# A full two-layer graph-attention kernel in raw Bass: five hand-synchronised engine programs, two batches in flight

A Trainium2 kernel in raw Bass, reviewed for correctness before it was run.

## The reference

~~~python
import numpy as np
import jax
import jax.numpy as jnp
def _softmax(x, axis=-1):
    return jax.nn.softmax(x, axis=axis)
def _gelu(x):
    return jax.nn.gelu(x, approximate=True)
def _silu(x):
    return jax.nn.silu(x)
def _sigmoid(x):
    return jax.nn.sigmoid(x)
def _layernorm(x, axis=-1, eps=1e-05):
    m = jnp.mean(x, axis=axis, keepdims=True)
    v = jnp.var(x, axis=axis, keepdims=True)
    return (x - m) / jnp.sqrt(v + eps)
def _scatter_add(tgt, idx, src, axis=0):
    return tgt.at[idx].add(src)
def _segment_sum(src, seg, n):
    return jax.ops.segment_sum(src, seg, n)
kernel_name = 'mk_adj_preln_d2_adj_r2_5a6507'
def setup_inputs(seed: int=0):
    np.random.seed(seed)
    _w = jnp.asarray
    def _rec_inputs():
        import jax
        import jax.numpy as jnp
        _gk = jax.random.key(seed)
        x = -0.0005207 + 1.001 * jax.random.normal(jax.random.fold_in(_gk, 1), (16, 512, 256), jnp.float32)
        _a = jax.random.bernoulli(jax.random.fold_in(_gk, 2), 0.03125, (16, 512, 512))
        adj = _a.astype(jnp.int32)
        return (x, adj)
    x, adj = _rec_inputs()
    def _L0_gnn_setup():
        import jax, jax.numpy as jnp
        import numpy as np
        NEG_INF = -1e+30
        NEG_SLOPE = 0.2
        key = jax.random.key(seed)
        k1, k2, k3, k4, k5 = jax.random.split(key, 5)
        B, N, D, H = (2, 1024, 256, 8)
        k = D // H
        return {'x': jax.random.normal(k1, (B, N, D), dtype=jnp.float32), 'A': jax.random.randint(k2, (B, N, N), 0, 2, dtype=jnp.int32), 'W_proj': jax.random.normal(k3, (D, D), dtype=jnp.float32) * (1.0 / np.sqrt(D)), 'W_att': jax.random.normal(k4, (H, 2 * k), dtype=jnp.float32) * (1.0 / np.sqrt(2 * k)), 'b_att': jax.random.normal(k5, (H,), dtype=jnp.float32) * 0.01}
    _L0_gnn_all = _L0_gnn_setup()
    _L0_gnn_in = {k: v for k, v in _L0_gnn_all.items() if k in ('W_proj', 'W_att', 'b_att')}
    del _L0_gnn_all
    def _L1_gnn_setup():
        import jax, jax.numpy as jnp
        import numpy as np
        NEG_INF = -1000000000.0
        NEG_SLOPE = 0.2
        def gat_layer(x, mask, W, a_src, a_dst, bias, concat):
            B, N, _ = x.shape
            H, F = a_src.shape
            xl = (x @ W).reshape(B, N, H, F)
            asrc = jnp.einsum('bnhf,hf->bnh', xl, a_src)
            adst = jnp.einsum('bnhf,hf->bnh', xl, a_dst)
            e = jax.nn.leaky_relu(asrc[:, :, None, :] + adst[:, None, :, :], NEG_SLOPE)
            e = jnp.where(mask[..., None], e, NEG_INF)
            attn = jax.nn.softmax(e, axis=1)
            out = jnp.einsum('bsdh,bshf->bdhf', attn, xl)
            if concat:
                out = out.reshape(B, N, H * F)
            else:
                out = out.mean(axis=2)
            return out + bias
        key = jax.random.key(seed)
        ks = jax.random.split(key, 10)
        B, N, Din, Fh, H, Dout = (8, 512, 256, 128, 4, 256)
        s = 0.05
        return {'adj': jax.random.randint(ks[0], (B, N, N), 0, 2, dtype=jnp.int32), 'x': jax.random.normal(ks[1], (B, N, Din), dtype=jnp.float32), 'W1': jax.random.normal(ks[2], (Din, H * Fh), dtype=jnp.float32) * s, 'att_src1': jax.random.normal(ks[3], (H, Fh), dtype=jnp.float32) * s, 'att_dst1': jax.random.normal(ks[4], (H, Fh), dtype=jnp.float32) * s, 'b1': jax.random.normal(ks[5], (H * Fh,), dtype=jnp.float32) * s, 'W2': jax.random.normal(ks[6], (H * Fh, Dout), dtype=jnp.float32) * s, 'att_src2': jax.random.normal(ks[7], (1, Dout), dtype=jnp.float32) * s, 'att_dst2': jax.random.normal(ks[8], (1, Dout), dtype=jnp.float32) * s, 'b2': jax.random.normal(ks[9], (Dout,), dtype=jnp.float32) * s}
    _L1_gnn_all = _L1_gnn_setup()
    _L1_gnn_in = {k: v for k, v in _L1_gnn_all.items() if k in ('W1', 'att_src1', 'att_dst1', 'b1', 'W2', 'att_src2', 'att_dst2', 'b2')}
    del _L1_gnn_all
    return {'x': x, 'adj': adj, 'L0_gnn_W_proj': _L0_gnn_in['W_proj'], 'L0_gnn_W_att': _L0_gnn_in['W_att'], 'L0_gnn_b_att': _L0_gnn_in['b_att'], 'L1_gnn_W1': _L1_gnn_in['W1'], 'L1_gnn_att_src1': _L1_gnn_in['att_src1'], 'L1_gnn_att_dst1': _L1_gnn_in['att_dst1'], 'L1_gnn_b1': _L1_gnn_in['b1'], 'L1_gnn_W2': _L1_gnn_in['W2'], 'L1_gnn_att_src2': _L1_gnn_in['att_src2'], 'L1_gnn_att_dst2': _L1_gnn_in['att_dst2'], 'L1_gnn_b2': _L1_gnn_in['b2']}
def reference(x, adj, L0_gnn_W_proj, L0_gnn_W_att, L0_gnn_b_att, L1_gnn_W1, L1_gnn_att_src1, L1_gnn_att_dst1, L1_gnn_b1, L1_gnn_W2, L1_gnn_att_src2, L1_gnn_att_dst2, L1_gnn_b2):
    import jax
    import jax.numpy as jnp
    def _L0_gnn_ref(x, A, W_proj, W_att, b_att):
        import jax, jax.numpy as jnp
        import numpy as np
        NEG_INF = -1e+30
        NEG_SLOPE = 0.2
        B, N, _ = x.shape
        H, two_k = W_att.shape
        k = two_k // 2
        xp = jnp.einsum('bnd,do->bno', x, W_proj)
        xh = xp.reshape(B, N, H, k).transpose(0, 2, 1, 3)
        a_src = jnp.einsum('bhnk,hk->bhn', xh, W_att[:, :k])
        a_dst = jnp.einsum('bhnk,hk->bhn', xh, W_att[:, k:])
        scores = a_src[:, :, :, None] + a_dst[:, :, None, :] + b_att[None, :, None, None]
        scores = jax.nn.leaky_relu(scores, negative_slope=NEG_SLOPE)
        mask = (A > 0)[:, None, :, :]
        scores = jnp.where(mask, scores, NEG_INF)
        att = jax.nn.softmax(scores, axis=-1)
        out = jax.nn.relu(jnp.einsum('bhij,bhjk->bhik', att, xh))
        return out.transpose(0, 2, 1, 3).reshape(B, N, H * k)
    def _L1_gnn_ref(adj, x, W1, att_src1, att_dst1, b1, W2, att_src2, att_dst2, b2):
        import jax, jax.numpy as jnp
        import numpy as np
        NEG_INF = -1000000000.0
        NEG_SLOPE = 0.2
        def gat_layer(x, mask, W, a_src, a_dst, bias, concat):
            B, N, _ = x.shape
            H, F = a_src.shape
            xl = (x @ W).reshape(B, N, H, F)
            asrc = jnp.einsum('bnhf,hf->bnh', xl, a_src)
            adst = jnp.einsum('bnhf,hf->bnh', xl, a_dst)
            e = jax.nn.leaky_relu(asrc[:, :, None, :] + adst[:, None, :, :], NEG_SLOPE)
            e = jnp.where(mask[..., None], e, NEG_INF)
            attn = jax.nn.softmax(e, axis=1)
            out = jnp.einsum('bsdh,bshf->bdhf', attn, xl)
            if concat:
                out = out.reshape(B, N, H * F)
            else:
                out = out.mean(axis=2)
            return out + bias
        B, N, _ = adj.shape
        mask = (adj > 0) | jnp.eye(N, dtype=bool)[None]
        h = jax.nn.elu(gat_layer(x, mask, W1, att_src1, att_dst1, b1, concat=True))
        h = gat_layer(h, mask, W2, att_src2, att_dst2, b2, concat=False)
        return h
    h = jnp.maximum(_layernorm(x, axis=-1), 0.0)
    x = x + _L0_gnn_ref(h, adj, L0_gnn_W_proj, L0_gnn_W_att, L0_gnn_b_att)
    h = jnp.maximum(_layernorm(x, axis=-1), 0.0)
    x = x + _L1_gnn_ref(adj, h, L1_gnn_W1, L1_gnn_att_src1, L1_gnn_att_dst1, L1_gnn_b1, L1_gnn_W2, L1_gnn_att_src2, L1_gnn_att_dst2, L1_gnn_b2)
    return x
_drawn_inputs = setup_inputs
def setup_inputs(seed=0):
    import zlib
    import numpy as np
    out = dict(_drawn_inputs(seed))
    spreads = {}
    factors = {'L0_gnn_b_att': 64.0,
     'L1_gnn_att_src1': 6.59,
     'L1_gnn_att_dst1': 8.0,
     'L1_gnn_att_src2': 8.0,
     'L1_gnn_att_dst2': 22.726}
    for name, (base, spread) in spreads.items():
        noise = np.random.default_rng([zlib.crc32(name.encode()), seed]).standard_normal(out[name].shape)
        drawn = base * np.exp(spread * noise) if base else spread * noise
        out[name] = jnp.asarray(drawn.astype(out[name].dtype))
    for name, factor in factors.items():
        out[name] = (out[name] * factor).astype(out[name].dtype)
    return out
~~~

## The kernel

A first version; none has passed the check yet.

The kernel computes both pre-norm graph-attention blocks for 16 batches. It overlaps the second block of batch n with the first block of batch n+1 in one "joint" per step. Each attention weight exp(leaky_relu(a+d)) is factored as max(exp(0.8 d), exp(-0.8 a)) times per-row and per-column factors, so one VectorE instruction per 128-row block forms the masked weights and an extra value column yields the softmax denominator. Eight PSUM banks are shared through full/free counters, and every wait value is an affine function of the batch number, so the steady state runs inside `Fori`.

~~~python
from contextlib import ExitStack
import concourse.bass as bass
from concourse import mybir
ALU = mybir.AluOpType
ACT = mybir.ActivationFunctionType
AX_X = mybir.AxisListType.X
F32 = mybir.dt.float32
F32R = mybir.dt.float32r
BF16 = mybir.dt.bfloat16
I32 = mybir.dt.int32
P = 128
LO = 32
SLOPE = 0.2
EPS = 1e-5
LIFT = 60.0
TINY = 1e-37
class Signal:
    def __init__(self, sem, per_batch):
        self.sem, self.per_batch = sem, per_batch
    def after(self, n, k):
        return self.per_batch * n + k
class Bank:
    def __init__(self, tensor, full, free):
        self.t, self.full, self.free = tensor, full, free
def started(n, k=0):
    return not (isinstance(n, int) and n == 0 and k == 0)
def gnn_kernel(nc, x, adj, w_proj, w_att, b_att, w1, att_src1, att_dst1, b1, w2, att_src2, att_dst2, b2, out):
    B, N, D = x.shape
    H0, K2 = w_att.shape
    K0 = K2 // 2
    H1, F1 = att_src1.shape
    F2 = att_src2.shape[1]
    NB = N // P
    KB = D // P
    FB = H1 * F1 // P
    assert F1 == P and H0 * K0 == D and F2 == D and H0 % 4 == 0 and N == 512 and B % 2 == 0
    with ExitStack() as ctx:
        def sb(name, shape, dt=F32):
            return ctx.enter_context(nc.sbuf_tensor(name, shape, dt))
        def signal(name, per_batch=1):
            return Signal(ctx.enter_context(nc.semaphore(name)), per_batch)
        def bank(name, full, free):
            return Bank(ctx.enter_context(nc.psum_tensor(name, [P, 512], F32)),
                        signal(name + "_full", full), signal(name + "_free", free))
        a_m = bank("a_m", 4, 4)
        a_o = [bank("a_o0", 2, 4), bank("a_o1", 2, 4)]
        a_g = bank("a_g", 1 + H0, 1 + H0)
        b_m = bank("b_m", 3 + H1, 3 + H1)
        b_o = [bank("b_o0", 4, 8), bank("b_o1", 5, 9)]
        b_g = bank("b_g", H1 + 1, H1 + 1)
        WP = sb("WP", [P, KB, D])
        W1 = sb("W1", [P, KB, H1 * F1])
        W2 = sb("W2", [P, FB, F2])
        att0 = sb("att0", [P, H0, K2])
        att1 = sb("att1", [P, 2, H1, F1])
        att2 = sb("att2", [P, 2, F2])
        prod = sb("prod", [P, H1 * F1])
        rows_w = {"a": sb("rows_w0", [P, KB, LO + H0]), "b": sb("rows_w1", [P, KB, LO + H1]),
                  "c": sb("rows_w2", [P, FB, LO + 1])}
        batt = sb("batt", [H0, 1])
        b1c = sb("b1c", [P, H1])
        b2r = sb("b2r", [P, F2])
        ident = sb("ident", [P, P])
        identb = sb("identb", [P, P], BF16)
        pick32 = sb("pick32", [LO + H0, H0, P])
        pick = sb("pick", [LO + H0, H0, P], F32R)
        lift = sb("lift", [P, 1])
        one = sb("one", [P, 1])
        b1n = sb("b1n", [P, H1])
        power = sb("power", [P, NB])
        X = [sb(f"X{p}", [P, NB, D]) for p in range(2)]
        ADJ = sb("ADJ", [P, NB, N], I32)
        MASK = [sb(f"MASK{p}", [P, NB, N], BF16) for p in range(2)]
        MASKT = sb("MASKT", [P, NB, N], BF16)
        X1 = [sb(f"X1{p}", [P, NB, D]) for p in range(2)]
        X1B = sb("X1B", [P, NB, D])
        XM = sb("XM", [P, NB, D])
        T = sb("T", [P, H0 // 2, NB, 2 * K0])
        OUT = sb("OUT", [P, NB, F2])
        RM = sb("RM", [P, D])
        hsum = sb("hsum", [P, KB])
        none = sb("none", [P, NB])
        stats = {t: sb("stats_" + t, [P, NB, 6]) for t in "ab"}
        mv = {t: sb("mv_" + t, [P, NB, 5]) for t in "ab"}
        veps = {t: sb("veps_" + t, [P, NB]) for t in "ab"}
        rstd = {t: sb("rstd_" + t, [P, NB]) for t in "ab"}
        shift = {t: sb("shift_" + t, [P, NB]) for t in "ab"}
        Hn = {t: sb("H_" + t, [P, NB, D]) for t in "ab"}
        HT = {t: sb("HT_" + t, [P, KB, N]) for t in "ab"}
        GT = sb("GT", [P, FB, N])
        heads = {"a": H0, "b": H1, "c": 1}
        top = {t: sb("top_" + t, [LO + H0, 1]) for t in "abc"}
        atop = {t: sb("atop_" + t, [H0, 1]) for t in "abc"}
        top8 = {t: sb("top8_" + t, [LO + H0, 1]) for t in "abc"}
        top2 = {t: sb("top2_" + t, [LO + H0, 1]) for t in "abc"}
        top2lo = {t: sb("top2lo_" + t, [H0, 1]) for t in "abc"}
        Z = {t: sb("Z_" + t, [H0, N]) for t in "abc"}
        G = {t: sb("G_" + t, [H0, N]) for t in "abc"}
        GS = {t: sb("GS_" + t, [LO + heads[t], N], F32R) for t in "abc"}
        RT = {t: sb("RT_" + t, [P, N]) for t in "abc"}
        SC = {t: sb("SC_" + t, [P, NB, LO + heads[t]]) for t in "abc"}
        V0 = sb("V0", [P, NB, H0, K0 + 1])
        V1 = sb("V1", [P, NB, H1, F1 + 1])
        V2 = sb("V2", [P, NB, F2 + 1])
        GB = {t: [sb(f"GB_{t}{q}", [P, N]) for q in range(2)] for t in "ab"}
        W = {t: [sb(f"W_{t}{q}", [P, NB, N]) for q in range(2)] for t in "ab"}
        den = {t: sb("den_" + t, [P, 8]) for t in "ab"}
        rden = {t: sb("rden_" + t, [P, 8]) for t in "ab"}
        Y = sb("Y", [P, NB, F1])
        EX = sb("EX", [P, N])
        EM = sb("EM", [P, N])
        RL = sb("RL", [P, N])
        NR = sb("NR", [P, N])
        w_in = signal("w_in")
        cst = signal("cst")
        cst_b = signal("cst_b")
        setup = signal("setup")
        x_in = [signal(f"x_in{p}", 8) for p in range(2)]
        adj_in = signal("adj_in", 16)
        s_bn = {t: signal("bn_" + t, NB) for t in "ab"}
        s_mv = {t: signal("mv_done_" + t, 5) for t in "ab"}
        s_ve = {t: signal("veps_done_" + t) for t in "ab"}
        s_rstd = {t: signal("rstd_done_" + t) for t in "ab"}
        s_shift = {t: signal("shift_done_" + t) for t in "ab"}
        s_h = {t: signal("h_done_" + t, NB) for t in "ab"}
        s_top = {t: signal("top_done_" + t) for t in "abc"}
        s_small = {t: signal("small_done_" + t, 4) for t in "abc"}
        s_z = {t: signal("z_done_" + t) for t in "abc"}
        s_g = {t: signal("g_done_" + t) for t in "abc"}
        s_gh = {t: signal("g_high_" + t) for t in "abc"}
        s_gl = {t: signal("g_low_" + t) for t in "abc"}
        s_den = {t: signal("den_col_" + t) for t in "abc"}
        s_mask = signal("mask_done")
        s_diag = signal("diag_done", 2)
        s_w = {"a": signal("weights_a", H0), "b": signal("weights_b", H1 + 1)}
        s_pv = {"a": signal("sums_a", H0), "b": signal("sums_b", H1 + 1)}
        s_half = signal("half_sums_b", H1 + NB - 1)
        s_den_r = {"a": signal("den_a", H0 // 2), "b": signal("den_b", 2 * H1 + NB)}
        s_rden = {"a": signal("rden_a", H0 // 2), "b": signal("rden_b", 2 * H1 + NB)}
        s_none = signal("none_done")
        s_xm = signal("xm_done", NB)
        s_x1 = signal("x1_done", H0 // 2)
        s_ex = signal("exp_done", H1)
        s_em = signal("em_done", H1)
        s_gt = signal("gt_done", H1)
        s_x1b = signal("x1b_done")
        s_fin = signal("fin_done", NB)
        s_out = signal("out_done", 16)
        N_W = 16 * 11
        block = ctx.enter_context(nc.Block())
        @block.sync
        def _(sp):
            def load(n, p):
                if started(n) and not (isinstance(n, int) and n < 2):
                    sp.wait_ge(s_xm.sem, s_xm.after(n - 2, NB))
                sp.dma_start(X[p][:], x[n].rearrange("(b p) d -> p b d", p=P)).then_inc(x_in[p].sem, 16)
                if started(n):
                    sp.wait_ge(s_mask.sem, s_mask.after(n - 1, 1))
                sp.dma_start(ADJ[:], adj[n].rearrange("(b p) j -> p b j", p=P)).then_inc(adj_in.sem, 16)
            def store(n):
                sp.wait_ge(s_fin.sem, s_fin.after(n, NB))
                sp.dma_start(out[n].rearrange("(b p) d -> p b d", p=P), OUT[:]).then_inc(s_out.sem, 16)
            load(0, 0)
            for dst, src in (
                (WP[:], w_proj.rearrange("(k p) o -> p k o", p=P)),
                (W1[:], w1.rearrange("(k p) o -> p k o", p=P)),
                (W2[:], w2.rearrange("(k p) o -> p k o", p=P)),
                (att0[:], w_att.partition_broadcast(P)),
                (att1[:, 0], att_dst1.partition_broadcast(P)),
                (att1[:, 1], att_src1.partition_broadcast(P)),
                (att2[:, 0], att_dst2[0].partition_broadcast(P)),
                (att2[:, 1], att_src2[0].partition_broadcast(P)),
                (b2r[:], b2.partition_broadcast(P)),
                (batt[:], b_att.rearrange("(h a) -> h a", a=1)),
                (b1c[:], b1.rearrange("(h p) -> p h", p=P)),
            ):
                with nc.allow_non_contiguous_dma(reason="two short vectors, once"):
                    sp.dma_start(dst, src).then_inc(w_in.sem, 16)
            load(1, 1)
            with sp.Fori(0, B // 2 - 1) as i:
                for p in range(2):
                    load(2 * i + 2 + p, p)
                    store(2 * i + p)
            store(B - 2)
            store(B - 1)
            sp.wait_ge(s_out.sem, s_out.after(B - 1, 16))
        def joints(engine, joint):
            joint(None, None, 0, 0)
            joint(0, 0, 1, 1)
            with engine.Fori(0, B // 2 - 1) as i:
                joint(2 * i + 1, 1, 2 * i + 2, 0)
                joint(2 * i + 2, 0, 2 * i + 3, 1)
            joint(B - 1, (B - 1) % 2, None, None)
        @block.gpsimd
        def _(pool):
            pool.memset(ident[:], 0.0).then_inc(cst.sem, 1)
            pool.memset(pick32[:], 0.0).then_inc(cst.sem, 1)
            pool.memset(lift[:], LIFT).then_inc(cst.sem, 1)
            pool.memset(power[:], -0.5).then_inc(cst.sem, 1)
            pool.memset(one[:], 1.0).then_inc(cst.sem, 1)
            pool.wait_ge(cst.sem, 5)
            pool.affine_select(out=ident[:], in_=ident[:], compare_op=ALU.not_equal, fill=1.0, base=0,
                               pattern=[[-1, P]], channel_multiplier=1).then_inc(cst.sem, 1)
            pool.affine_select(out=pick32[:], in_=pick32[:], compare_op=ALU.not_equal, fill=1.0, base=0,
                               pattern=[[-1, H0], [0, P]], channel_multiplier=1).then_inc(cst.sem, 1)
            pool.wait_ge(cst.sem, 7)
            pool.affine_select(out=pick32[:], in_=pick32[:], compare_op=ALU.not_equal, fill=1.0, base=-LO,
                               pattern=[[-1, H0], [0, P]], channel_multiplier=1).then_inc(cst.sem, 1)
            pool.tensor_copy(identb[:], ident[:]).then_inc(cst.sem, 1)
            for t in "abc":
                pool.memset(RT[t][:], 0.0).then_inc(cst.sem, 1)
            pool.wait_ge(cst.sem, 12)
            def rstd_of(t, n):
                pool.wait_ge(s_ve[t].sem, s_ve[t].after(n, 1))
                pool.tensor_tensor(rstd[t][:], veps[t][:], power[:], ALU.pow).then_inc(s_rstd[t].sem, 1)
            def elu(n, h):
                pool.wait_ge(s_ex.sem, s_ex.after(n, h + 1))
                pool.tensor_tensor(EM[:], EX[:], one[:].to_broadcast([P, N]), ALU.subtract).then_inc(s_em.sem, 1)
                pool.wait_ge(s_em.sem, s_em.after(n, h + 1))
                pool.tensor_tensor(GT[:, h, :], EM[:], RL[:], ALU.add).then_inc(s_gt.sem, 1)
            def x1(n, p, g):
                if g == 0:
                    pool.wait_ge(s_xm.sem, s_xm.after(n, NB))
                else:
                    pool.wait_ge(a_o[g % 2].free.sem, a_o[g % 2].free.after(n, 3 + g // 2))
                c = slice(2 * K0 * g, 2 * K0 * (g + 1))
                pool.tensor_tensor(X1[p][:, :, c], T[:, g], XM[:, :, c], ALU.add).then_inc(s_x1.sem, 1)
            def x1b(n, p):
                if started(n):
                    pool.wait_ge(s_fin.sem, s_fin.after(n - 1, NB))
                pool.tensor_tensor(X1B[:], X1[p][:], b2r[:].unsqueeze(1).to_broadcast([P, NB, F2]),
                                   ALU.add).then_inc(s_x1b.sem, 1)
            def joint(nb, pb, na, pa):
                if na is not None:
                    rstd_of("a", na)
                if nb is not None:
                    x1b(nb, pb)
                    elu(nb, 0)
                if na is not None:
                    x1(na, pa, 0)
                if nb is not None:
                    elu(nb, 1)
                    elu(nb, 2)
                if na is not None:
                    x1(na, pa, 1)
                if nb is not None:
                    elu(nb, 3)
                if na is not None:
                    x1(na, pa, 2)
                    x1(na, pa, 3)
                    rstd_of("b", na)
            pool.wait_ge(w_in.sem, N_W)
            joints(pool, joint)
        @block.scalar
        def _(act):
            act.wait_ge(cst.sem, 12)
            act.wait_ge(w_in.sem, N_W)
            act.wait_ge(cst_b.sem, 2)
            def normalize(t, n, src):
                act.wait_ge(s_shift[t].sem, s_shift[t].after(n, 1))
                for b in range(NB):
                    act.activation(Hn[t][:, b, :], src[:, b, :], ACT.Relu, bias=shift[t][:, b:b + 1],
                                   scale=rstd[t][:, b:b + 1]).then_inc(s_h[t].sem, 1)
            def h_transposed(t, n, banks):
                for k, bk in enumerate(banks):
                    act.wait_ge(bk.full.sem, bk.full.after(n, 1))
                    act.activation(HT[t][:, k, :], bk.t[:], ACT.Copy,
                                   accum_out=hsum[:, k:k + 1] if t == "a" else None).then_inc(bk.free.sem, 1)
            def row_exps(t, n, bk, use):
                nh = heads[t]
                act.wait_ge(s_small[t].sem, s_small[t].after(n, 4))
                act.activation(RT[t][LO:LO + nh, :], bk.t[LO:LO + nh, :], ACT.Exp, bias=top8[t][LO:LO + nh, :],
                               scale=1.0 - SLOPE)
                act.wait_ge(s_z[t].sem, s_z[t].after(n, 1))
                act.activation(RT[t][0:nh, :], bk.t[LO:LO + nh, :], ACT.Exp, bias=top2[t][LO:LO + nh, :],
                               scale=SLOPE).then_inc(bk.free.sem, 1)
                act.activation(G[t][0:nh, :], Z[t][0:nh, :], ACT.Exp, bias=lift[0:nh, :],
                               scale=SLOPE - 1.0).then_inc(s_g[t].sem, 1)
                act.wait_ge(s_g[t].sem, s_g[t].after(n, 1))
                act.activation(GS[t][0:nh, :], G[t][0:nh, :], ACT.Copy).then_inc(s_gh[t].sem, 1)
            def mask_transposed(n):
                if started(n):
                    act.wait_ge(s_w["a"].sem, s_w["a"].after(n - 1, H0))
                for half, (bk, use) in enumerate(((a_m, 2), (a_g, 1))):
                    act.wait_ge(bk.full.sem, bk.full.after(n, use))
                    act.activation(MASKT[:, 2 * half:2 * half + 2, :],
                                   bk.t[:].bitcast(BF16).rearrange("p (b i) -> p b i", b=2),
                                   ACT.Copy).then_inc(bk.free.sem, 1)
            def mean_row(n):
                act.wait_ge(a_m.full.sem, a_m.full.after(n, 4))
                act.activation(RM[:], a_m.t[:, 0:D], ACT.Relu, scale=1.0 / N).then_inc(a_m.free.sem, 1)
            def gates(t, n, h, q, bk, per, first):
                act.wait_ge(bk.full.sem, bk.full.after(n, first + h + 1))
                if not (isinstance(n, int) and n == 0 and h < 2):
                    act.wait_ge(s_w[t].sem, s_w[t].after(n, h - 1))
                act.activation(GB[t][q][:], bk.t[:], ACT.Copy).then_inc(bk.free.sem, 1)
            def gates_a(n, h):
                gates("a", n, h, h % 2, a_g, H0, 1)
            def gates_b(n, p, h):
                gates("b", n, h, (p + h) % 2, b_g, H1 + 1, 0)
            def elu_parts(n, h):
                act.wait_ge(b_m.full.sem, b_m.full.after(n, 3 + h))
                if started(n, h):
                    act.wait_ge(s_gt.sem, s_gt.after(n, h))
                act.activation(RL[:], b_m.t[:], ACT.Relu, bias=b1c[:, h:h + 1])
                act.activation(NR[:], b_m.t[:], ACT.Relu, bias=b1n[:, h:h + 1], scale=-1.0).then_inc(b_m.free.sem, 1)
                act.wait_ge(b_m.free.sem, b_m.free.after(n, 3 + h))
                act.activation(EX[:], NR[:], ACT.Exp, scale=-1.0).then_inc(s_ex.sem, 1)
            def values2(n, half):
                bk = b_o[half]
                act.wait_ge(s_den["c"].sem, s_den["c"].after(n, 1))
                act.wait_ge(bk.full.sem, bk.full.after(n, 4 + half))
                for j in range(2):
                    b = 2 * half + j
                    ins = act.activation(V2[:, b, 0:F2], bk.t[:, j * F2:(j + 1) * F2], ACT.Copy,
                                         scale=SC["c"][:, b, 0:1])
                ins.then_inc(bk.free.sem, 1)
            def joint(nb, pb, na, pa):
                A, Bt = na is not None, nb is not None
                if Bt:
                    h_transposed("b", nb, (b_m, b_o[0]))
                if A:
                    act.wait_ge(x_in[pa].sem, x_in[pa].after(na, 16 - 8 * pa))
                    normalize("a", na, X[pa])
                    h_transposed("a", na, (a_m, a_o[0]))
                if Bt:
                    row_exps("b", nb, b_o[1], 1)
                if A:
                    row_exps("a", na, a_o[1], 1)
                    mask_transposed(na)
                    mean_row(na)
                if Bt:
                    gates_b(nb, pb, 0)
                if A:
                    gates_a(na, 0)
                for h in range(H1):
                    if Bt and h + 1 < H1:
                        gates_b(nb, pb, h + 1)
                    if Bt and h >= 1:
                        elu_parts(nb, h - 1)
                    if A:
                        gates_a(na, h + 1)
                if A:
                    gates_a(na, 5)
                if Bt:
                    elu_parts(nb, 3)
                if A:
                    gates_a(na, 6)
                if Bt:
                    row_exps("c", nb, b_o[1], 8)
                if A:
                    gates_a(na, 7)
                if Bt:
                    values2(nb, 0)
                    values2(nb, 1)
                    gates_b(nb, pb, H1)
                if A:
                    normalize("b", na, X1[pa])
            joints(act, joint)
        @block.vector
        def _(dve):
            dve.memset(rows_w["a"][:], 0.0).then_inc(setup.sem, 1)
            dve.memset(rows_w["b"][:], 0.0).then_inc(setup.sem, 1)
            dve.memset(rows_w["c"][:], 0.0).then_inc(setup.sem, 1)
            for t in "abc":
                dve.memset(GS[t][:].bitcast(F32), 0.0).then_inc(setup.sem, 1)
            done = 6
            dve.wait_ge(w_in.sem, N_W)
            dve.wait_ge(setup.sem, done)
            folds = []
            for k in range(KB):
                for s in range(2):
                    folds.append((WP[:, k, :].rearrange("p (h c) -> p h c", h=H0), att0[:, :, s * K0:(s + 1) * K0],
                                  rows_w["a"][:, k, s * LO:s * LO + H0], H0, K0))
                    folds.append((W1[:, k, :].rearrange("p (h c) -> p h c", h=H1), att1[:, s],
                                  rows_w["b"][:, k, s * LO:s * LO + H1], H1, F1))
            for k in range(FB):
                for s in range(2):
                    folds.append((W2[:, k:k + 1, :], att2[:, s:s + 1, :], rows_w["c"][:, k, s * LO:s * LO + 1], 1, F2))
            for w, att, dst, nh, c in folds:
                pr = prod[:, 0:nh * c].rearrange("p (h c) -> p h c", h=nh)
                dve.tensor_tensor(pr, w, att, ALU.mult).then_inc(setup.sem, 1)
                done += 1
                dve.wait_ge(setup.sem, done)
                dve.tensor_reduce(dst, pr, AX_X, ALU.add).then_inc(setup.sem, 1)
                done += 1
                dve.wait_ge(setup.sem, done)
            dve.wait_ge(cst.sem, 12)
            dve.tensor_copy(pick[:], pick32[:]).then_inc(cst_b.sem, 1)
            dve.tensor_scalar(b1n[:], b1c[:], -1.0, None, ALU.mult).then_inc(cst_b.sem, 1)
            def statistics(t, n, src):
                for b in range(NB):
                    dve.bn_stats(stats[t][:, b, :], src[:, b, :]).then_inc(s_bn[t].sem, 1)
                dve.wait_ge(s_bn[t].sem, s_bn[t].after(n, NB))
                even, odd = stats[t][:, :, 0:3], stats[t][:, :, 3:6]
                dve.tensor_tensor(mv[t][:, :, 0], even[:, :, 1], odd[:, :, 1], ALU.add).then_inc(s_mv[t].sem, 1)
                dve.tensor_tensor(mv[t][:, :, 1], even[:, :, 1], odd[:, :, 1], ALU.subtract).then_inc(s_mv[t].sem, 1)
                dve.tensor_tensor(mv[t][:, :, 2], even[:, :, 2], odd[:, :, 2], ALU.add).then_inc(s_mv[t].sem, 1)
                dve.wait_ge(s_mv[t].sem, s_mv[t].after(n, 3))
                dve.scalar_tensor_tensor(mv[t][:, :, 3], mv[t][:, :, 1], 0.25, mv[t][:, :, 1], ALU.mult,
                                         ALU.mult).then_inc(s_mv[t].sem, 1)
                dve.tensor_scalar(mv[t][:, :, 4], mv[t][:, :, 2], 1.0 / D, EPS, ALU.mult,
                                  ALU.add).then_inc(s_mv[t].sem, 1)
                dve.wait_ge(s_mv[t].sem, s_mv[t].after(n, 5))
                if started(n):
                    dve.wait_ge(s_h[t].sem, s_h[t].after(n - 1, NB))
                dve.tensor_tensor(veps[t][:], mv[t][:, :, 3], mv[t][:, :, 4], ALU.add).then_inc(s_ve[t].sem, 1)
            def mean_shift(t, n):
                dve.wait_ge(s_rstd[t].sem, s_rstd[t].after(n, 1))
                dve.scalar_tensor_tensor(shift[t][:], mv[t][:, :, 0], -0.5, rstd[t][:], ALU.mult,
                                         ALU.mult).then_inc(s_shift[t].sem, 1)
            def bounds(t, n, bk, use):
                nh = heads[t]
                dve.wait_ge(bk.full.sem, bk.full.after(n, use))
                dve.tensor_reduce(top[t][LO:LO + nh, :], bk.t[LO:LO + nh, :], AX_X, ALU.max).then_inc(s_top[t].sem, 1)
                dve.wait_ge(s_top[t].sem, s_top[t].after(n, 1))
                if t == "a":
                    dve.tensor_copy(top2lo[t][0:nh, :], top[t][LO:LO + nh, :]).then_inc(s_small[t].sem, 1)
                    dve.wait_ge(s_small[t].sem, s_small[t].after(n, 1))
                    dve.tensor_tensor(atop[t][0:nh, :], top2lo[t][0:nh, :], batt[:], ALU.add).then_inc(s_small[t].sem, 1)
                else:
                    dve.tensor_copy(atop[t][0:nh, :], top[t][LO:LO + nh, :]).then_inc(s_small[t].sem, 2)
                dve.tensor_scalar(top8[t][LO:LO + nh, :], top[t][LO:LO + nh, :], SLOPE - 1.0, LIFT, ALU.mult,
                                  ALU.add).then_inc(s_small[t].sem, 1)
                dve.tensor_scalar(top2[t][LO:LO + nh, :], top[t][LO:LO + nh, :], -SLOPE, None,
                                  ALU.mult).then_inc(s_small[t].sem, 1)
                dve.wait_ge(s_small[t].sem, s_small[t].after(n, 4))
                dve.tensor_scalar(Z[t][0:nh, :], bk.t[0:nh, :], atop[t][0:nh, :], 0.0, ALU.add,
                                  ALU.max).then_inc(s_z[t].sem, 1)
            def gate_low(t, n):
                nh = heads[t]
                dve.wait_ge(s_gh[t].sem, s_gh[t].after(n, 1))
                dve.tensor_tensor(GS[t][LO:LO + nh, :], G[t][0:nh, :], GS[t][0:nh, :].bitcast(F32),
                                  ALU.subtract).then_inc(s_gl[t].sem, 1)
            def scalars(t, n, bk, use, dst):
                w = LO + heads[t]
                dve.wait_ge(bk.full.sem, bk.full.after(n, use))
                dve.tensor_copy(SC[t][:], bk.t[:].rearrange("p (b w) -> p b w", b=NB)[:, :, 0:w]).then_inc(bk.free.sem, 1)
                dve.wait_ge(bk.free.sem, bk.free.after(n, use))
                dve.tensor_copy(dst, SC[t][:, :, 0:heads[t]]).then_inc(s_den[t].sem, 1)
            def values0(n, half):
                bk = a_o[half]
                dve.wait_ge(bk.full.sem, bk.full.after(n, 2))
                for j in range(2):
                    b = 2 * half + j
                    ins = dve.tensor_tensor(V0[:, b, :, 0:K0],
                                            bk.t[:, j * D:(j + 1) * D].rearrange("p (h c) -> p h c", h=H0),
                                            SC["a"][:, b, 0:H0].unsqueeze(2).to_broadcast([P, H0, K0]), ALU.mult)
                ins.then_inc(bk.free.sem, 1)
            def values1(n, b):
                bk = b_o[b % 2]
                dve.wait_ge(bk.full.sem, bk.full.after(n, 2 + b // 2))
                dve.tensor_tensor(V1[:, b, :, 0:F1], bk.t[:].rearrange("p (h c) -> p h c", h=H1),
                                  SC["b"][:, b, 0:H1].unsqueeze(2).to_broadcast([P, H1, F1]),
                                  ALU.mult).then_inc(bk.free.sem, 1)
            def weights(t, s, n, h, q, bk, first, hh, mask):
                dve.wait_ge(bk.free.sem, bk.free.after(n, first + h + 1))
                if not (isinstance(n, int) and n == 0 and h < 2):
                    dve.wait_ge(s_pv[t].sem, s_pv[t].after(n, h - 1))
                for b in range(NB):
                    ins = dve.scalar_tensor_tensor(W[t][q][:, b, :], GB[t][q][:], SC[s][:, b, LO + hh:LO + hh + 1],
                                                   mask[:, b, :], ALU.max, ALU.mult)
                ins.then_inc(s_w[t].sem, 1)
            def weights_a(n, h):
                if h == 0:
                    dve.wait_ge(a_m.free.sem, a_m.free.after(n, 2))
                    dve.wait_ge(a_g.free.sem, a_g.free.after(n, 1))
                weights("a", "a", n, h, h % 2, a_g, 1, h, MASKT)
            def weights_b(n, p, h):
                if h == 0:
                    dve.wait_ge(s_diag.sem, s_diag.after(n, 2))
                s, hh = ("b", h) if h < H1 else ("c", 0)
                weights("b", s, n, h, (p + h) % 2, b_g, 0, hh, MASK[p])
            def inverse(t, n, k, src, w):
                dve.tensor_scalar(den[t][:, 0:w], src, TINY, None, ALU.max).then_inc(s_den_r[t].sem, 1)
                dve.wait_ge(s_den_r[t].sem, s_den_r[t].after(n, k))
                dve.reciprocal(rden[t][:, 0:w], den[t][:, 0:w]).then_inc(s_rden[t].sem, 1)
                dve.wait_ge(s_rden[t].sem, s_rden[t].after(n, k))
            def outputs0(n, p, g):
                bk = a_o[g % 2]
                dve.wait_ge(s_pv["a"].sem, s_pv["a"].after(n, 2 * g + 2))
                sums = bk.t[:, 0:2 * NB * (K0 + 1)].rearrange("p (g c) -> p g c", c=K0 + 1)
                inverse("a", n, g + 1, sums[:, :, K0], 2 * NB)
                if g == 0:
                    dve.tensor_scalar(none[:], den["a"][:].rearrange("p (b h) -> p b h", h=2)[:, :, 0], TINY, None,
                                      ALU.is_le).then_inc(s_none.sem, 1)
                dve.scalar_tensor_tensor(T[:, g].rearrange("p b (h c) -> p (b h) c", h=2), sums[:, :, 0:K0], 0.0,
                                         rden["a"][:].unsqueeze(2).to_broadcast([P, 2 * NB, K0]), ALU.max,
                                         ALU.mult).then_inc(bk.free.sem, 1)
                if g == 0:
                    dve.wait_ge(s_none.sem, s_none.after(n, 1))
                    dve.wait_ge(a_m.free.sem, a_m.free.after(n, 4))
                    for b in range(NB):
                        dve.scalar_tensor_tensor(XM[:, b, :], RM[:], none[:, b:b + 1], X[p][:, b, :], ALU.mult,
                                                 ALU.add).then_inc(s_xm.sem, 1)
            def outputs1(n, h):
                for half in range(2):
                    bk = b_o[half]
                    if half == 0:
                        dve.wait_ge(s_half.sem, s_half.after(n, h + 1))
                    else:
                        dve.wait_ge(s_pv["b"].sem, s_pv["b"].after(n, h + 1))
                    sums = bk.t[:, 0:2 * (F1 + 1)].rearrange("p (b c) -> p b c", c=F1 + 1)
                    inverse("b", n, 2 * h + half + 1, sums[:, :, F1], 2)
                    if h:
                        dve.wait_ge(b_m.full.sem, b_m.full.after(n, 2 + h))
                    dve.tensor_tensor(Y[:, 2 * half:2 * half + 2, :], sums[:, :, 0:F1],
                                      rden["b"][:, 0:2].unsqueeze(2).to_broadcast([P, 2, F1]),
                                      ALU.mult).then_inc(bk.free.sem, 1)
            def final(n):
                dve.wait_ge(s_x1b.sem, s_x1b.after(n, 1))
                if started(n):
                    dve.wait_ge(s_out.sem, s_out.after(n - 1, 16))
                for b in range(NB):
                    bk = b_o[b % 2]
                    if b < NB - 1:
                        dve.wait_ge(s_half.sem, s_half.after(n, H1 + b + 1))
                    else:
                        dve.wait_ge(s_pv["b"].sem, s_pv["b"].after(n, H1 + 1))
                    inverse("b", n, 2 * H1 + b + 1, bk.t[:, F2:F2 + 1], 1)
                    dve.scalar_tensor_tensor(OUT[:, b, :], bk.t[:, 0:F2], rden["b"][:, 0:1], X1B[:, b, :], ALU.mult,
                                             ALU.add).then_inc(s_fin.sem, 1)
            def mask(n, p):
                dve.wait_ge(adj_in.sem, adj_in.after(n, 16))
                dve.tensor_scalar(MASK[p][:], ADJ[:], 0.0, None, ALU.is_gt).then_inc(s_mask.sem, 1)
            def diagonal(n, p):
                dve.wait_ge(a_g.full.sem, a_g.full.after(n, 1))
                flat = MASK[p][:].rearrange("p b j -> p (b j)")
                step = N + P
                head = flat[:, 0:(NB - 1) * step].rearrange("p (b c) -> p b c", c=step)[:, :, 0:P]
                tail = flat[:, (NB - 1) * step:NB * N]
                dve.tensor_tensor(head, head, identb[:].unsqueeze(1).to_broadcast([P, NB - 1, P]),
                                  ALU.max).then_inc(s_diag.sem, 1)
                dve.tensor_tensor(tail, tail, identb[:], ALU.max).then_inc(s_diag.sem, 1)
            def joint(nb, pb, na, pa):
                A, Bt = na is not None, nb is not None
                if A:
                    dve.wait_ge(x_in[pa].sem, x_in[pa].after(na, 16 - 8 * pa))
                    statistics("a", na, X[pa])
                    mean_shift("a", na)
                    mask(na, pa)
                if Bt:
                    bounds("b", nb, b_o[1], 1)
                if A:
                    bounds("a", na, a_o[1], 1)
                if Bt:
                    gate_low("b", nb)
                if A:
                    gate_low("a", na)
                if Bt:
                    scalars("b", nb, b_m, 2, V1[:, :, :, F1])
                if A:
                    diagonal(na, pa)
                    scalars("a", na, a_m, 3, V0[:, :, :, K0])
                if Bt:
                    values1(nb, 0)
                if A:
                    values0(na, 0)
                    values0(na, 1)
                if Bt:
                    for b in range(1, NB):
                        values1(nb, b)
                for h in range(H1):
                    if Bt:
                        weights_b(nb, pb, h)
                        if h:
                            outputs1(nb, h - 1)
                    if A:
                        if h == 2:
                            outputs0(na, pa, 0)
                        weights_a(na, h)
                if Bt:
                    outputs1(nb, H1 - 1)
                if A:
                    weights_a(na, 4)
                    outputs0(na, pa, 1)
                    weights_a(na, 5)
                if Bt:
                    bounds("c", nb, b_o[1], 4)
                if A:
                    weights_a(na, 6)
                if Bt:
                    gate_low("c", nb)
                    scalars("c", nb, b_m, 7, V2[:, :, F2:F2 + 1])
                if A:
                    outputs0(na, pa, 2)
                    weights_a(na, 7)
                if Bt:
                    weights_b(nb, pb, H1)
                if A:
                    outputs0(na, pa, 3)
                    dve.wait_ge(s_x1.sem, s_x1.after(na, H0 // 2))
                    statistics("b", na, X1[pa])
                    mean_shift("b", na)
                if Bt:
                    final(nb)
            joints(dve, joint)
        @block.tensor
        def _(pe):
            def claim(bk, n, k):
                if started(n, k):
                    pe.wait_ge(bk.free.sem, bk.free.after(n, k))
            def transpose_h(t, n, banks):
                pe.wait_ge(s_h[t].sem, s_h[t].after(n, NB))
                for k, bk in enumerate(banks):
                    claim(bk, n, 0)
                    for b in range(NB):
                        ins = pe.transpose(bk.t[:, b * P:(b + 1) * P], Hn[t][:, b, k * P:(k + 1) * P], ident[:])
                    ins.then_inc(bk.full.sem, 1)
            def score_rows(t, n, src, nk, bk, use):
                claim(bk, n, use)
                for k in range(nk):
                    ins = pe.matmul(bk.t[0:LO + heads[t], :], rows_w[t][:, k, :], src[:, k, :],
                                    start=(k == 0), stop=(k == nk - 1))
                ins.then_inc(bk.full.sem, 1)
            def h_ready(n, banks):
                for bk in banks:
                    pe.wait_ge(bk.free.sem, bk.free.after(n, 1))
            def transpose_scalars(t, n, rows_bank, rows_use, bk, use):
                pe.wait_ge(rows_bank.free.sem, rows_bank.free.after(n, rows_use))
                claim(bk, n, use)
                for b in range(NB):
                    ins = pe.transpose(bk.t[:, b * P:(b + 1) * P], RT[t][:, b * P:(b + 1) * P], ident[:])
                ins.then_inc(bk.full.sem, 1)
            def project0(n, half):
                bk = a_o[half]
                claim(bk, n, 1)
                for j in range(2):
                    b = 2 * half + j
                    for k in range(KB):
                        ins = pe.matmul(bk.t[:, j * D:(j + 1) * D], HT["a"][:, k, b * P:(b + 1) * P], WP[:, k, :],
                                        start=(k == 0), stop=(k == KB - 1))
                ins.then_inc(bk.full.sem, 1)
            def project1(n, b):
                bk = b_o[b % 2]
                claim(bk, n, 1 + b // 2)
                for k in range(KB):
                    ins = pe.matmul(bk.t[:], HT["b"][:, k, b * P:(b + 1) * P], W1[:, k, :],
                                    start=(k == 0), stop=(k == KB - 1))
                ins.then_inc(bk.full.sem, 1)
            def project2(n, half):
                bk = b_o[half]
                claim(bk, n, 7 + half)
                for j in range(2):
                    b = 2 * half + j
                    for k in range(FB):
                        ins = pe.matmul(bk.t[:, j * F2:(j + 1) * F2], GT[:, k, b * P:(b + 1) * P], W2[:, k, :],
                                        start=(k == 0), stop=(k == FB - 1))
                ins.then_inc(bk.full.sem, 1)
            def transpose_mask(n, p):
                pe.wait_ge(s_mask.sem, s_mask.after(n, 1))
                for half, (bk, use) in enumerate(((a_m, 1), (a_g, 0))):
                    claim(bk, n, use)
                    dst = bk.t[:].bitcast(BF16)
                    for jb in range(2):
                        j = 2 * half + jb
                        for b in range(NB):
                            ins = pe.transpose(dst[:, jb * N + b * P:jb * N + (b + 1) * P],
                                               MASK[p][:, b, j * P:(j + 1) * P], identb[:])
                    ins.then_inc(bk.full.sem, 1)
            def mean_row(n):
                claim(a_m, n, 3)
                for k in range(KB):
                    ins = pe.matmul(a_m.t[:, 0:D], hsum[:, k:k + 1].to_broadcast([P, P]), WP[:, k, :],
                                    start=(k == 0), stop=(k == KB - 1))
                ins.then_inc(a_m.full.sem, 1)
            def spread(t, n, h, bk, use):
                w = LO + heads[t]
                claim(bk, n, use)
                pe.wait_ge(s_gl[t].sem, s_gl[t].after(n, 1))
                pe.matmul(bk.t[:], pick[0:w, h, :], GS[t][:], start=True, stop=True).then_inc(bk.full.sem, 1)
            def spread_a(n, h):
                spread("a", n, h, a_g, 1 + h)
            def spread_b(n, h):
                if h < H1:
                    spread("b", n, h, b_g, h)
                else:
                    spread("c", n, 0, b_g, h)
            def sums0(n, h):
                bk = a_o[(h // 2) % 2]
                pe.wait_ge(s_w["a"].sem, s_w["a"].after(n, h + 1))
                if h == 0:
                    pe.wait_ge(s_den["a"].sem, s_den["a"].after(n, 1))
                    for o in a_o:
                        pe.wait_ge(o.free.sem, o.free.after(n, 2))
                if h % 2 == 0:
                    claim(bk, n, 2 + h // 4)
                for b in range(NB):
                    at = (2 * b + h % 2) * (K0 + 1)
                    for j in range(NB):
                        ins = pe.matmul(bk.t[:, at:at + K0 + 1], W["a"][h % 2][:, j, b * P:(b + 1) * P],
                                        V0[:, j, h, :], start=(j == 0), stop=(j == NB - 1))
                ins.then_inc(s_pv["a"].sem, 1)
            def sums1(n, p, h):
                pe.wait_ge(s_w["b"].sem, s_w["b"].after(n, h + 1))
                if h == 0:
                    pe.wait_ge(s_den["b"].sem, s_den["b"].after(n, 1))
                    for o in b_o:
                        pe.wait_ge(o.free.sem, o.free.after(n, 3))
                for b in range(NB):
                    bk = b_o[b // 2]
                    if b % 2 == 0:
                        claim(bk, n, 3 + h)
                    at = (b % 2) * (F1 + 1)
                    for j in range(NB):
                        ins = pe.matmul(bk.t[:, at:at + F1 + 1], W["b"][(p + h) % 2][:, j, b * P:(b + 1) * P],
                                        V1[:, j, h, :], start=(j == 0), stop=(j == NB - 1))
                    if b == 1:
                        ins.then_inc(s_half.sem, 1)
                ins.then_inc(s_pv["b"].sem, 1)
            def sums2(n, p):
                pe.wait_ge(s_w["b"].sem, s_w["b"].after(n, H1 + 1))
                for o, used in zip(b_o, (8, 9)):
                    pe.wait_ge(o.free.sem, o.free.after(n, used))
                for b in range(NB):
                    bk = b_o[b % 2]
                    if b >= 2:
                        pe.wait_ge(s_fin.sem, s_fin.after(n, b - 1))
                    for j in range(NB):
                        ins = pe.matmul(bk.t[:, 0:F2 + 1], W["b"][(p + H1) % 2][:, j, b * P:(b + 1) * P], V2[:, j, :],
                                        start=(j == 0), stop=(j == NB - 1))
                    if b < NB - 1:
                        ins.then_inc(s_half.sem, 1)
                ins.then_inc(s_pv["b"].sem, 1)
            def transpose_y(n, h):
                for o in b_o:
                    pe.wait_ge(o.free.sem, o.free.after(n, 4 + h))
                claim(b_m, n, 2 + h)
                for b in range(NB):
                    ins = pe.transpose(b_m.t[:, b * P:(b + 1) * P], Y[:, b, :], ident[:])
                ins.then_inc(b_m.full.sem, 1)
            def joint(nb, pb, na, pa):
                A, Bt = na is not None, nb is not None
                if Bt:
                    if started(nb):
                        pe.wait_ge(s_fin.sem, s_fin.after(nb - 1, NB))
                    transpose_h("b", nb, (b_m, b_o[0]))
                if A:
                    transpose_h("a", na, (a_m, a_o[0]))
                if Bt:
                    h_ready(nb, (b_m, b_o[0]))
                    score_rows("b", nb, HT["b"], KB, b_o[1], 0)
                if A:
                    h_ready(na, (a_m, a_o[0]))
                    score_rows("a", na, HT["a"], KB, a_o[1], 0)
                if Bt:
                    project1(nb, 0)
                if A:
                    project0(na, 0)
                    transpose_mask(na, pa)
                if Bt:
                    transpose_scalars("b", nb, b_o[1], 1, b_m, 1)
                if A:
                    transpose_scalars("a", na, a_o[1], 1, a_m, 2)
                    mean_row(na)
                    project0(na, 1)
                if Bt:
                    for b in range(1, NB):
                        project1(nb, b)
                    spread_b(nb, 0)
                if A:
                    spread_a(na, 0)
                for h in range(H1):
                    if Bt:
                        if h + 1 < H1:
                            spread_b(nb, h + 1)
                        sums1(nb, pb, h)
                        if h:
                            transpose_y(nb, h - 1)
                    if A:
                        spread_a(na, h + 1)
                        sums0(na, h)
                if A:
                    spread_a(na, 5)
                    sums0(na, 4)
                if Bt:
                    transpose_y(nb, H1 - 1)
                if A:
                    spread_a(na, 6)
                    sums0(na, 5)
                if Bt:
                    pe.wait_ge(s_gt.sem, s_gt.after(nb, H1))
                    score_rows("c", nb, GT, FB, b_o[1], 7)
                    project2(nb, 0)
                if A:
                    spread_a(na, 7)
                    sums0(na, 6)
                if Bt:
                    transpose_scalars("c", nb, b_o[1], 8, b_m, 6)
                    project2(nb, 1)
                    spread_b(nb, H1)
                if A:
                    sums0(na, 7)
                if Bt:
                    sums2(nb, pb)
            pe.wait_ge(cst.sem, 12)
            pe.wait_ge(w_in.sem, N_W)
            pe.wait_ge(cst_b.sem, 2)
            joints(pe, joint)
_INS = ['x', 'adj', 'L0_gnn_W_proj', 'L0_gnn_W_att', 'L0_gnn_b_att', 'L1_gnn_W1', 'L1_gnn_att_src1',
        'L1_gnn_att_dst1', 'L1_gnn_b1', 'L1_gnn_W2', 'L1_gnn_att_src2', 'L1_gnn_att_dst2', 'L1_gnn_b2']
_OUTS = [((16, 512, 256), 'float32')]
def kernel(**inputs):
    import numpy as _np
    import concourse.bacc as _bacc
    from concourse import mybir as _mybir
    from concourse.bass_utils import run_bass_kernel_spmd as _run
    nc = _bacc.Bacc("TRN2", target_bir_lowering=False, num_devices=1)
    arrays, args = {}, []
    for name in _INS:
        a = _np.ascontiguousarray(inputs[name])
        arrays[f"in_{name}_dram"] = a
        args.append(nc.dram_tensor(f"in_{name}_dram", a.shape, _mybir.dt.from_np(a.dtype), kind="ExternalInput").ap())
    for i, (shape, dtype) in enumerate(_OUTS):
        dt = _mybir.dt.from_np(_np.dtype(dtype))
        args.append(nc.dram_tensor(f"out_{i}_dram", shape, dt, kind="ExternalOutput").ap())
    gnn_kernel(nc, *args)
    r = _run(nc, [arrays], core_ids=[0])
    got = tuple(r.results[0][f"out_{i}_dram"] for i in range(len(_OUTS)))
    return got[0]
~~~

## The check

The check is the build for the chip, then a run in the instruction-level simulator with its race detector on. The run must end, and the outputs must be finite and agree with the reference within bounds. The ways it can end:

A. it passes
B. a data race: two accesses to the same memory (SBUF, PSUM or DRAM) that nothing orders, a PSUM bank conflict among them
C. a semaphore race: a wait that different increments can meet, or an increment or clear that is not ordered with a wait and can change what the wait sees
D. deadlock or hang: instructions wait on each other for ever, whether the build finds the cycle, the simulator stops, or the run times out
E. NaN or inf turns up in an output or on the way
F. wrong values: finite, but they differ from the reference by more than the check allows
G. a read of memory that was never written or still holds another tile's data, or an access out of bounds
H. the build refuses the kernel: no space, an operand or instruction that the hardware rules do not allow, or a check of the builder such as low-precision accumulation
I. the chip stops the program with an error

## The review, before the run

**Space.** The SBUF tensors sum to about 205,100 bytes per partition. The largest are `W` at 32 KiB, then `Z`, `G`, `GS`, `RT` together at 24 KiB. That is under the roughly 208 KiB the Trainium skill's SBUF page leaves on trn2. PSUM is eight [128, 512] fp32 banks, exactly full. About 75 semaphores are used.

**Bank counters, increments per batch.**
- `a_m`: transpose, mask, scalars and mean row give 4 full and 4 free.
- `a_g`: one mask use plus 8 spreads gives 9.
- `b_m`: 1+1+4+1 = 7. `b_g`: 5.
- `b_o0`: full 4 (transpose, project1 twice, project2), free 8.
- `b_o1`: full 5, free 9, with `row_exps("c")` as the eighth free and `values2` as the ninth.
- `sums2` has no free increment. Its banks are released by `s_fin`, which PE waits for before the next `transpose_h("b")`.
- Several free counters are bumped by both ACT and DVE, but PE's claim chains each use after the previous one.

**Other counters.**
- `s_half` is 4+3 = 7, and `s_den_r["b"]` is 8+4 = 12.
- `s_small` reaches 4 on both paths, since the non-"a" path uses `then_inc(s_small[t].sem, 2)`.
- `x_in` has per_batch 8: batch 2 waits for 32 and batch 3 waits for 24+8 = 32, matching two loads each.
- `cst` reaches 12, and `w_in` reaches 11·16 = 176.

**Double buffers.** For block b, q = (p+h)%2 with five uses per batch, so parity follows 5n+h. `gates` waits for `s_w` at h-1 and `weights` waits for `s_pv` at h-1, each naming the use two back.

**Reuse in flight.**
- `Y` waits for `b_m.full` at 2+h. At h=0 the previous `scalars("c")` has already waited past it.
- `T` and `XM` are guarded by the `s_x1` wait before `statistics("b")`.
- `X` reloads after `s_xm`, `ADJ` after `s_mask`, and `OUT` after `s_out`.
- `MASKT` waits for the previous batch's eight `s_w`.
- `diagonal` waits for `a_g.full`, so PE has finished reading the unmodified mask.
- `Z`, `G`, `GS`, `RT` and `top8` are reused only after chains through `s_gh`, `bk.full` or the gates.

**Same-engine read after write.** `SC`, `rden`, `none`, `atop`, `NR`, `EM` and `G` each have an explicit wait.

**Deadlock.** The tightest chain is ACT `elu_parts(2)` → pool `elu(1)` → `x1(na,0)` → `s_xm` → DVE `outputs0(0)` at h=2 → `sums0(1)` → `weights_a(1)`. It only reaches backwards. `bounds("c")` needs `s_gt`=4, hence `elu_parts(3)` and `transpose_y(3)`, all ahead of `weights_a(6)`. SP's load(2i+3) needs mask 2i+2, whose inputs are already issued. The first and last half-joints drop whole chains consistently.

**PSUM overlap.** After `s_small` reaches 4, DVE reads `bk.t[0:nh, :]` for `Z` while ACT reads `bk.t[LO:LO + nh, :]` in the same bank. The first is quadrant 0 and the second quadrant 1, which the Trainium skill's PSUM page allows. The second exp waits for `s_z`, so `free` covers both readers.

**Accumulation.** Several groups share a bank, but each finishes before the next `start`. Clearing written-bits leaves finished sums intact.

**Numerics.** With `LIFT` 60, weights reach about e^60 ≈ 1e26 and sums about 6e28, well inside fp32. The clamp at Z=0 only changes a factor that cancels. Empty rows in block 0 fall to `TINY`, give T=0 and add the mean row. The diagonal offset b·(N+P) is right. The 0.25·(difference)² + M2/D variance matches `bn_stats` fields if field 2 is count·variance.

**Initialisation.** `RT`, `GS` and `rows_w` are zeroed over their full extent before PE reads them, and `pick32` before it is copied into `pick`.

**Least trusted.** The float32r path is the weakest place: `GS[t][:].bitcast(F32)` is cleared as fp32 while the matmul reads float32r, including rows 8 to 31 that nothing else writes. A builder that checks producers could object. The compute increment by 2, and the many register-valued waits inside `Fori`, are further builder risks.

Chances: A 57%, B 9%, C 4%, D 5%, E 2%, F 6%, G 2%, H 14%, I 1%.

Forecast: A

## The result

The version passed the check.

## Why

No earlier try and no run with a part left out is shown. The pass says the whole holds in the simulator on the drawn inputs; the reasons below come from the code.

**PSUM banks shared by PE, ACT and DVE.** Each use has a number. In `b_o1` the frees run: `row_exps("b")` 1, `values1(1)` 2, `values1(3)` 3, `outputs1` 4 to 7, `row_exps("c")` 8, `values2` 9. `claim(bk, n, 7 + half)` and `zip(b_o, (8, 9))` fit that list. `sums2` raises no free count, so `pe.wait_ge(s_fin.sem, s_fin.after(nb - 1, NB))` is what keeps the next batch's `transpose_h("b")` off `b_o0`, and the `score_rows` after it off `b_o1`, while `final` still reads them. Without that line the free counts alone would admit PE too early.

**Two readers of one score bank.** ACT raises the bank's free count after its second exp, although DVE reads rows `0:nh` of the same bank for `Z`. `act.wait_ge(s_z[t].sem, s_z[t].after(n, 1))` makes that one count speak for both readers. While they overlap, ACT is on partitions from 32 and DVE on partitions from 0, which are different quadrants.

**DMA counters.** `x_in` has one semaphore per parity, and `load` waits for `s_xm` of batch n-2 before it reuses one. At most one X load per semaphore is in flight. With a single semaphore for both parities, loads 0 and 1 could together make up a count of 16 before either had landed. `adj_in` is paced by `s_mask`, and `s_out` by the wait in `final`.

**Double buffers with an odd count.** Block b uses `W` and `GB` five times a batch, so use 5n+h has the parity of n+h, which is `(p + h) % 2`. Plain `h % 2` would give use 4 of one batch and use 0 of the next the same buffer, while the waits at `h - 1` cover nothing later than the use two back.

**Operand start partitions.** `top2lo` moves the maxima from partition 32 to 0 before the add with `batt`. The Trainium skill's VectorE page says the compiler refuses a `tensor_tensor` whose SBUF inputs start at different partitions. Adding `top[t][LO:...]` to `batt` directly would be that case.

**Initialisation.** `RT` is cleared on all 128 partitions because PE transposes all of them. `GS` is cleared because the spread contracts over every row, including the gap below `LO`. Since the simulator fills unwritten memory with NaN, leaving out the `RT` clear would feed NaN to PE.

**Numerics.** The weight is e^{0.2(k-top)}·max(e^{60-0.8Z}, e^{60+0.8(k-top)}). When q+top is negative, Z=0 makes the first arm at least as large as the second for every j, so it cancels in the quotient. A non-empty row stays above `TINY` (about e^-85) if its best neighbour in the second arm lies less than about 145 below `top`.

**Not settled.** An adjacency row of 512 entries at density 1/32 is empty with probability about 9e-8, so among 8192 rows one is expected about 0.0007 times. The `none` and `RM` instructions run in every batch, but the case of a nonzero `none`, in which `RM` reaches the output, has very probably not arisen with the drawn inputs. Its correctness then rests on reading alone, and no run with a row emptied on purpose is shown. The margin against the tolerance is not shown either.

## On a chip

The simulator pass leaves open the chip's own rounding of float32r in the `pick`/`GS` product, and all timing. The overlap of ACT and DVE on different quadrants of one PSUM bank is supported by the PSUM page the review cites, which reports such pairs clean on trn2. For the float32r rounding nothing is shown beyond the code's high and low split.

## The review in hindsight

The forecast was right. Two steps decided it: numbering the uses per batch of six of the eight banks (4, 9, 7, 5, 8, 9; `a_o0` and `a_o1`, with 4 frees each, were not listed) against the `claim` arguments, and following the one long chain, "ACT `elu_parts(2)` → pool `elu(1)` → `x1(na,0)`", back to work already issued. The parity 5n+h and the release of the `sums2` banks through `s_fin` were also found and closed.

Besides the two unlisted banks, whose counts do hold, there are two real gaps. The numerics bound only the large side ("weights reach about e^60"). The small side is where `TINY` could mistake a weak row for an empty one, and no lower bound on the denominators was worked out. The empty-row path was declared sound without noting that the drawn adjacency almost never contains such a row, so a pass could not confirm it.

The place named as least trusted, the float32r clear through `bitcast(F32)`, and the increment by 2 were both accepted. The 14% on a builder refusal was a fair reserve, since nothing shown before the run settled what the builder demands of a float32r producer.

## What to carry to other kernels

When engines share PSUM banks through counters, list every use of each bank in order for one batch and check each wait against that list; look especially for a use that raises no count and find what else releases it. For a double buffer used an odd number of times per trip, take the parity from the running total. Where several engines read one bank, check that the one release count follows all of them, and that no two of them touch the same 32-partition quadrant of it at once. Check also whether the drawn inputs reach a special-case path before taking a pass as evidence for it.
